# A change to a kernel

A Trainium2 kernel in raw Bass. Each change is traced through the code before it is run; then its result is given, and at the end why.

## The inputs

The reference program's inputs, by name, type and shape:

~~~text
x: float32 [2500, 256]
src: int32 [82500]
dst: int32 [82500]
edge_attr_256: float32 [82500, 256]
L0_gnn_We1: float32 [256, 512]
L0_gnn_be1: float32 [512]
L0_gnn_We2: float32 [512, 256]
L0_gnn_be2: float32 [256]
L0_gnn_Wn1: float32 [256, 512]
L0_gnn_bn1: float32 [512]
L0_gnn_Wn2: float32 [512, 256]
L0_gnn_bn2: float32 [256]
L0_gnn_eps: float32 [1]
~~~

## The kernel

This version passes the check below. Parts that the changes do not touch are left out, as marked.

~~~python
from contextlib import ExitStack
import concourse.bass as bass
from concourse import mybir
ALU = mybir.AluOpType
ACT = mybir.ActivationFunctionType
AX = mybir.AxisListType
F32 = mybir.dt.float32
F32R = mybir.dt.float32r
I32 = mybir.dt.int32
P = 128
NODES = 2500
EDGES = 82500
F = 256
HID = 512
EB = 512
J = EB // P
Q = 32
S = EB // Q
KF = F // P
KH = HID // P
BLOCKS = -(-EDGES // EB)
OVERLAP = BLOCKS * EB - EDGES
WIN = -(-NODES // P)
TAILN = NODES - (WIN - 1) * P
GROUPS = WIN // J
LOOP = (BLOCKS - 4) // 2
LN_EPS = 1e-5
FAR = 8192.0
def gnn_program(nc, x, src, dst, edge, We1, be1, We2, be2, Wn1, bn1, Wn2, bn2, eps, out):
    assert WIN % J == 0 and BLOCKS % 2 == 0 and BLOCKS > P and EB == 4 * P
    ctx = ExitStack()
    with ctx:
        def sb(name, shape, dt=F32):
            return ctx.enter_context(nc.sbuf_tensor(name, shape, dt))
        def bank(name, shape):
            return ctx.enter_context(nc.psum_tensor(name, shape, F32))
        def sem(name):
            return ctx.enter_context(nc.semaphore(name))
        htab = nc.dram_tensor("h_rows", (WIN * P, F), F32, kind="Internal").ap()
        wtab = nc.dram_tensor("windows", (2 * P, 2), I32, kind="Internal").ap()
        h_sb = sb("h_sb", [P, WIN, F])
        acc = sb("acc", [P, WIN, F])
        w1 = {k: [sb(f"w1{k}_{p}", [P, KF, HID], F32R) for p in ("hi", "lo")] for k in ("e", "n")}
        w2 = {k: [sb(f"w2{k}_{p}", [P, KH, F], F32R) for p in ("hi", "lo")] for k in ("e", "n")}
        b1 = {k: sb(f"b1{k}", [P, KH]) for k in ("e", "n")}
        b2 = {k: sb(f"b2{k}", [P, F]) for k in ("e", "n")}
        ep1 = sb("ep1", [P, 1])
# ... lines 48 to 54 left out
        hg = [sb(f"hg{i}", [P, J, F]) for i in range(2)]
# ... lines 56 to 58 left out
        sel = [sb(f"sel{i}", [P, J, P], F32R) for i in range(2)]
        sel_x = sb("sel_x", [P, J, P], F32R)
        node_id = sb("node_id", [P, WIN * P])
        part_id = sb("part_id", [P, 1])
        ident = sb("ident", [P, P])
        dst_i, src_i, dst_f, src_f, dst_far = (
            h_sb[:, 4 * n:4 * n + 4, :].rearrange("p t f -> p (t f)").rearrange("p (c e) -> p c e", c=2)
            for n in range(5))
        dst_i, src_i = dst_i.bitcast(I32), src_i.bitcast(I32)
        lim_f = sb("lim_f", [P, 2, 2])
        lim_i = sb("lim_i", [P, 2, 2], I32)
        win_i = sb("win_i", [P, 2, 2], I32)
        win_n = sb("win_n", [P, 2, 2], I32)
        win_row = sb("win_row", [1, 2 * BLOCKS], I32)
        dst_col = sb("dst_col", [P, BLOCKS, J])
        src_col = sb("src_col", [P, BLOCKS, J], I32)
        idx_now = [sb(f"idx_now{i}", [P, J], I32) for i in range(2)]
        stats = sb("stats", [P, WIN, 6])
        mv = sb("mv", [P, WIN, 2])
# ... lines 78 to 85 left out
        psH = [bank(f"psH{i}", [P, EB]) for i in range(3)]
        psM = [bank(f"psM{q}", [P, 2, F]) for q in range(2)]
        psA = bank("psA", [P, EB])
        H_BANK = [0, 1, 2, 0]
        x_in = [sem(f"x_in{g}") for g in range(GROUPS)]
        src_in = sem("src_in")
        dst_in = sem("dst_in")
# ... lines 93 to 97 left out
        wtab_out = sem("wtab_out")
        wrow_in = sem("wrow_in")
# ... lines 100 to 106 left out
        dst_float = sem("dst_float")
        src_T = sem("src_T")
        dst_T = sem("dst_T")
        src_cols = sem("src_cols")
        dst_cols = sem("dst_cols")
        win_done = sem("win_done")
        ln_var = sem("ln_var")
        ln_sqrt = sem("ln_sqrt")
        ln_z = sem("ln_z")
        acc_relu = sem("acc_relu")
        acc_init = sem("acc_init")
        h_done = sem("h_done")
        eps_done = sem("eps_done")
        whi_done = sem("whi_done")
        wlo_done = sem("wlo_done")
# ... lines 122 to 134 left out
        sel_done = sem("sel_done")
        agg_done = sem("agg_done")
        added = sem("added")
        selx_done = sem("selx_done")
# ... lines 139 to 145 left out
        def staged(t, k):
            return t[:, :, :].rearrange("p a b -> p (a b)").rearrange("p (k h) -> p k h", k=k)
        def rows(t):
            return t.rearrange("(t p) f -> p t f", p=P)
        W1_IN, W2_IN, WN1_IN, WN2_IN = w_in
        FULLN = (WIN - 1) * P
        @block.sync
        def _(sp):
            sp.wait_ge(pads_done, 3)
            last = BLOCKS - 1 - P
            sp.dma_start(src_i[:, 0, :], src[0:P * EB].rearrange("(s e) -> s e", e=EB)).then_inc(src_in, 16)
            sp.dma_start(src_i[0:last, 1, :],
                         src[P * EB:(BLOCKS - 1) * EB].rearrange("(s e) -> s e", e=EB)).then_inc(src_in, 16)
            sp.dma_start(src_i[last:last + 1, 1, :],
                         src[EDGES - EB:EDGES].rearrange("(o e) -> o e", o=1)).then_inc(src_in, 16)
            for g in range(GROUPS):
                full = min((g + 1) * EB, FULLN)
                sp.dma_start(acc[:, g * J:full // P, :], rows(x[g * EB:full, :])).then_inc(x_in[g], 16)
            sp.dma_start(acc[0:TAILN, WIN - 1, :], x[FULLN:NODES, :]).then_inc(x_in[GROUPS - 1], 16)
            def load(par, start):
                for q in range(P // Q):
                    sp.dma_start(e_in[par][q * Q:(q + 1) * Q, :, :],
                                 edge[bass.ds(start, EB), 2 * Q * q:2 * Q * (q + 1)].rearrange(
                                     "(s g) f -> s g f", g=S)).then_inc(e_loaded[par], 16)
            load(0, 0)
            load(1, EB)
            sp.dma_start(dst_i[:, 0, :], dst[0:P * EB].rearrange("(s e) -> s e", e=EB)).then_inc(dst_in, 16)
            sp.dma_start(dst_i[0:last, 1, :],
                         dst[P * EB:(BLOCKS - 1) * EB].rearrange("(s e) -> s e", e=EB)).then_inc(dst_in, 16)
            sp.dma_start(dst_i[last:last + 1, 1, OVERLAP:EB],
                         dst[(BLOCKS - 1) * EB:EDGES].rearrange("(o e) -> o e", o=1)).then_inc(dst_in, 16)
            for g in range(GROUPS):
                sp.wait_ge(h_done, g + 1)
                sp.dma_start(rows(htab[g * EB:(g + 1) * EB, :]), h_sb[:, g * J:(g + 1) * J, :]
                             ).then_inc(htab_out, 16)
            sp.wait_ge(win_done, 2)
            sp.dma_start(wtab.rearrange("(c p) w -> p c w", p=P), win_n[:, :, :]).then_inc(wtab_out, 16)
            sp.wait_ge(wtab_out, 16)
            sp.dma_start(win_row[:, :], wtab[0:BLOCKS, :].rearrange("(o b) w -> o (b w)", o=1)).then_inc(wrow_in, 16)
            with sp.Fori(0, (BLOCKS - 4) // 2) as i:
                for par in range(2):
                    sp.wait_ge(tr_done, 2 * i + par + 1)
# ... lines 188 to 192 left out
            def x_again(g):
                if g < 2:
                    sp.wait_ge(pre_done, 2 * (BLOCKS - 2 + g) + 2)
                if (g + 1) * J < WIN:
                    sp.dma_start(hg[g % 2][:, :, :], rows(x[g * EB:(g + 1) * EB, :])).then_inc(x_back[g % 2], 16)
                else:
                    sp.dma_start(hg[g % 2][:, 0:J - 1, :], rows(x[g * EB:FULLN, :])).then_inc(x_back[g % 2], 16)
                    sp.dma_start(hg[g % 2][0:TAILN, J - 1, :], x[FULLN:NODES, :]).then_inc(x_back[g % 2], 16)
            x_again(0)
            x_again(1)
            for g in range(GROUPS):
                for q in range(2):
                    t0 = g * J + 2 * q
                    sp.wait_ge(pre_done, 2 * (BLOCKS + g) + q + 1)
                    if t0 + 2 < WIN:
                        sp.dma_start(rows(out[t0 * P:(t0 + 2) * P, :]), pre[q][:, :, :]).then_inc(out_done[q], 16)
                    else:
                        sp.dma_start(out[t0 * P:(t0 + 1) * P, :], pre[q][:, 0, :]).then_inc(out_done[q], 16)
                        sp.dma_start(out[(t0 + 1) * P:NODES, :], pre[q][0:TAILN, 1, :]).then_inc(out_done[q], 16)
                if g + 2 < GROUPS:
                    x_again(g + 2)
            sp.wait_ge(out_done[0], 16 * GROUPS)
            sp.wait_ge(out_done[1], 16 * (GROUPS + 1))
        @block.gpsimd
        def _(pool):
            nc.gpsimd.iota(part_id[:, :], [[0, 1]], base=0, channel_multiplier=1,
                           allow_small_or_imprecise_dtypes=True).then_inc(iota_done, 1)
            nc.gpsimd.iota(node_id[:, 0:P], [[1, P]], base=0, channel_multiplier=0,
                           allow_small_or_imprecise_dtypes=True).then_inc(iota_done, 1)
            nc.gpsimd.iota(node_id[:, P:WIN * P], [[1, (WIN - 1) * P]], base=P, channel_multiplier=0,
                           allow_small_or_imprecise_dtypes=True).then_inc(iota_wide, 1)
            def gather(b, rnd, par, wait=True):
                if wait:
                    pool.wait_ge(pre_done, 2 * b - 2)
# ... lines 227 to 234 left out
                        in_offset=bass.IndirectOffsetOnAxis(ap=idx_now[par][:, j:j + 1], axis=0),
                    ).then_inc(gathered[par], 16)
            pool.wait_ge(small_in, 80)
            for g in range(GROUPS):
                pool.wait_ge(acc_relu, g + 1)
                nc.gpsimd.tensor_tensor(
                    h_sb[:, g * J:(g + 1) * J, :], acc[:, g * J:(g + 1) * J, :],
                    b2["e"][:, :].rearrange("p (o f) -> p o f", o=1).to_broadcast([P, J, F]),
                    ALU.add).then_inc(h_done, 1)
            pool.wait_ge(src_cols, 2)
            pool.wait_ge(wlo_done, 2)
            pool.wait_ge(htab_out, 16 * GROUPS)
            gather(0, 0, 0, wait=False)
            gather(1, 0, 1, wait=False)
# ... lines 249 to 252 left out
        def _(pe):
            pe.wait_ge(ident_done, 1)
            def index_T(tab, banks, ready, done):
                pe.wait_ge(ready, 1)
                for c in range(2):
                    for j in range(J):
                        last = nc.tensor.transpose(
                            banks[c][:, j * P:(j + 1) * P], tab[:, c, j * P:(j + 1) * P], ident[:, :])
                    last.then_inc(done, 1)
            def T(g):
                for k in range(KF):
                    if g > 0:
                        pe.wait_ge(nlo_done, 2 * g + k - 1)
                    for j in range(J):
                        last = nc.tensor.transpose(psT[k][:, j * P:(j + 1) * P],
                                                   acc[:, g * J + j, k * P:(k + 1) * P], ident[:, :])
                    last.then_inc(t_done, 1)
            def M1(b, par, kind, first=False):
                hi, lo = w1[kind]
                if kind == "e":
                    pe.wait_ge(elo_done, b + 1)
                else:
                    pe.wait_ge(nlo_done, 2 * (b - BLOCKS) + 2)
                for m in range(KH):
                    if m == 3:
                        pe.wait_ge(hfull_done, 4 * b + 1)
                    elif not first:
                        pe.wait_ge(hfull_done, 4 * b if m == 0 else 4 * b - 3 + m)
                    ps = psH[H_BANK[m]][:, :]
                    c = slice(m * P, (m + 1) * P)
                    for k in range(KF):
                        nc.tensor.matmul(ps, hi[:, k, c], eT_hi[par][:, k, :], start=(k == 0), stop=False)
                        nc.tensor.matmul(ps, hi[:, k, c], eT_lo[par][:, k, :], start=False, stop=False)
                        last = nc.tensor.matmul(ps, lo[:, k, c], eT_hi[par][:, k, :],
                                                start=False, stop=(k == KF - 1))
                    last.then_inc(m1_done, 1)
            def M2(b, par, kind, first=False):
                hi, lo = w2[kind]
                pe.wait_ge(hlo_done, 4 * b + 4)
                for j in range(J):
                    if j % 2 == 0 and not first:
                        pe.wait_ge(pre_done, 2 * b - 1 + j // 2)
                    ps = psM[j // 2][:, j % 2, :]
                    c = slice(j * P, (j + 1) * P)
                    for k in range(KH):
                        nc.tensor.matmul(ps, hid_hi[par][:, k, c], hi[:, k, :], start=(k == 0), stop=False)
                        nc.tensor.matmul(ps, hid_hi[par][:, k, c], lo[:, k, :], start=False, stop=False)
                        last = nc.tensor.matmul(ps, hid_lo[par][:, k, c], hi[:, k, :],
                                                start=False, stop=(k == KH - 1))
                    last.then_inc(m2_done, 1)
            extra = pe.alloc_register("pe_further_windows")
            pe.reg_mov(extra, 0)
            def sum_window(par, s):
                for j in range(J):
                    nc.tensor.matmul(psA[:, 0:F], s[:, j, :], msg_hi[par][:, j, :], start=(j == 0), stop=False)
                    last = nc.tensor.matmul(psA[:, 0:F], s[:, j, :], msg_lo[par][:, j, :],
                                            start=False, stop=(j == J - 1))
                return last
            def AGG(b, par, first=False):
                more = pe.value_load(win_row[0:1, bass.ds(2 * b + 1, 1)], min_val=0, max_val=WIN - 1)
                before = pe.snap(extra, min_val=0, max_val=BLOCKS * WIN)
                pe.wait_ge(mlo_done, 2 * b + 2)
                pe.wait_ge(sel_done, b + 1)
                if not first:
                    pe.wait_ge(added, b)
                    pe.wait_ge(addedx, before + 1)
                sum_window(par, sel[par]).then_inc(agg_done, 1)
                return before, more
            def AGGX(b, par, state):
                before, more = state
                with pe.If(more > 0):
                    with pe.Fori(1, more + 1) as w:
                        pe.wait_ge(added, b + 1)
                        pe.wait_ge(selx_done, before + w)
                        pe.wait_ge(addedx, before + w)
                        sum_window(par, sel_x).then_inc(aggx_done, 1)
                pe.reg_add(extra, extra, more)
            index_T(src_f, [psA[:, :], psH[2][:, :]], src_float, src_T)
            index_T(dst_f, [psM[q][:, :, :].rearrange("p a b -> p (a b)") for q in range(2)],
                    dst_float, dst_T)
            pe.wait_ge(src_cols, 2)
            pe.wait_ge(wlo_done, 1)
            M1(0, 0, "e", first=True)
            M1(1, 1, "e")
            pe.wait_ge(wlo_done, 2)
            pe.wait_ge(dst_cols, 2)
            M2(0, 0, "e", first=True)
            pe.wait_ge(wrow_in, 16)
            M1(2, 0, "e")
            state = AGG(0, 0, first=True)
            M2(1, 1, "e")
# ... lines 344 to 358 left out
            n_all = pe.snap(extra, min_val=0, max_val=BLOCKS * WIN)
            pe.wait_ge(added, BLOCKS)
            pe.wait_ge(addedx, n_all + 1)
            pe.wait_ge(wlo_done, 4)
# ... lines 363 to 372 left out
        def _(act):
# ... lines 374 to 385 left out
            act.dma_start(eps_t[:, :], eps.rearrange("(o f) -> o f", o=1).to_broadcast([P, 1])
                          ).then_inc(small_in, 16)
            def w_hi(w_sem, loads, stage, k, dest):
                act.wait_ge(w_sem, 16 * loads)
                nc.scalar.copy(dest[:, :, :], staged(stage, k)).then_inc(whi_done, 1)
            def E_HI(b, par, first=False):
                act.wait_ge(tr_done, b + 1)
                if not first:
                    act.wait_ge(m1_done, 4 * b - 4)
                nc.scalar.copy(eT_hi[par][:, :, :], eT[:, :, :]).then_inc(ehi_done, 1)
            def NODE_HI(g):
                for k in range(KF):
                    act.wait_ge(t_done, 2 * g + k + 1)
                    act.wait_ge(m1_done, 4 * (BLOCKS + g) - 4)
                    nc.scalar.copy(eT_hi[g % 2][:, k, :], psT[k][:, :]).then_inc(nhi_done, 1)
            def HIDDEN(b, par, kind, first=0):
                if not first:
                    act.wait_ge(m2_done, 4 * b - 4)
                for m in range(KH):
                    act.wait_ge(m1_done, 4 * b + m + 1)
                    nc.scalar.activation(hid_hi[par][:, m, :], psH[H_BANK[m]][:, :], ACT.Relu,
                                         bias=b1[kind][:, m:m + 1])
                    if first < 2 or m >= 2:
                        act.wait_ge(hlo_done, 4 * b + m - 1)
                    nc.scalar.activation(hid[:, m % 2, :], psH[H_BANK[m]][:, :], ACT.Relu,
                                         bias=b1[kind][:, m:m + 1]).then_inc(hfull_done, 1)
            def MSG_HI(b, par):
                for q in range(2):
                    act.wait_ge(pre_done, 2 * b + q + 1)
                    nc.scalar.activation(msg_hi[par][:, 2 * q:2 * q + 2, :], pre[q][:, :, :], ACT.Relu
                                         ).then_inc(mhi_done, 1)
            w_hi(W1_IN, P // Q, hg[0], KF, w1["e"][0])
            w_hi(W2_IN, 1, hg[1], KH, w2["e"][0])
            act.wait_ge(ln_var, 1)
            nc.scalar.activation(std0[:, :], var_e[:, :], ACT.Sqrt).then_inc(ln_sqrt, 1)
            E_HI(0, 0, first=True)
            for g in range(GROUPS):
                act.wait_ge(ln_z, g + 1)
                nc.scalar.activation(acc[:, g * J:(g + 1) * J, :], h_sb[:, g * J:(g + 1) * J, :], ACT.Relu
                                     ).then_inc(acc_relu, 1)
            act.wait_ge(small_in, 80)
            HIDDEN(0, 0, "e", first=2)
            E_HI(1, 1, first=True)
            HIDDEN(1, 1, "e", first=1)
            E_HI(2, 0)
            act.wait_ge(eps_done, 1)
            for g in range(GROUPS):
                act.wait_ge(h_done, g + 1)
                nc.scalar.activation(acc[:, g * J:(g + 1) * J, :], acc[:, g * J:(g + 1) * J, :], ACT.Copy,
                                     scale=ep1[:, 0:1]).then_inc(acc_init, 1)
            MSG_HI(0, 0)
            with act.Fori(0, LOOP) as i:
                for u in range(2):
# ... lines 439 to 445 left out
            MSG_HI(b - 1, 1)
            act.wait_ge(tr_done, BLOCKS)
            act.dma_start(staged(e_in[0], KF), Wn1.rearrange("(k p) h -> p k h", p=P)).then_inc(WN1_IN, 16)
            act.dma_start(staged(e_in[1], KH), Wn2.rearrange("(k p) h -> p k h", p=P)).then_inc(WN2_IN, 16)
            HIDDEN(b + 1, 1, "e")
            MSG_HI(b, 0)
# ... lines 452 to 460 left out
        def _(dve):
            step = [0]
            def chain(ins):
                step[0] += 1
                ins.then_inc(prep, 1)
                dve.wait_ge(prep, step[0])
            nc.vector.memset(src_i[:, 1, :], 0).then_inc(pads_done, 1)
            nc.vector.memset(dst_i[:, 1, :], -1).then_inc(pads_done, 1)
            nc.vector.memset(acc[:, WIN - 1, :], 0.0).then_inc(pads_done, 1)
# ... lines 470 to 472 left out
            def index_float(to, table):
                return nc.vector.tensor_copy(to.rearrange("b c (g s) -> b c g s", s=Q),
                                             table.rearrange("b c (s g) -> b c g s", s=Q))
            def index_cols(banks, col, ready, done):
                for c in range(2):
                    many = min(P, BLOCKS - c * P)
                    dve.wait_ge(ready, c + 1)
                    nc.vector.tensor_copy(col[:, c * P:c * P + many, :],
                                          banks[c].rearrange("p (j b) -> p b j", j=J)[:, 0:many, :]
                                          ).then_inc(done, 1)
            def w_lo(n, stage, k, hi, lo):
                dve.wait_ge(whi_done, n + 1)
                nc.vector.tensor_tensor(lo[:, :, :], staged(stage, k), hi[:, :, :].bitcast(F32), ALU.subtract
                                        ).then_inc(wlo_done, 1)
            def TR(b, rnd, par):
                dve.wait_ge(e_loaded[par], (P // Q) * 16 * (rnd + 1))
                if type(b) is not int or b > 0:
                    dve.wait_ge(elo_done, b)
                nc.vector.transpose(eT[:, :, :].rearrange("p k (g s) -> p g k s", s=Q),
                                    e_in[par][:, :, :].rearrange("p g (k r) -> p g k r", r=Q)
                                    ).then_inc(tr_done, 1)
            def E_LO(b, par, first=False):
                dve.wait_ge(ehi_done, b + 1)
                if not first:
                    dve.wait_ge(m1_done, 4 * b - 4)
                nc.vector.tensor_tensor(eT_lo[par][:, :, :], eT[:, :, :], eT_hi[par][:, :, :].bitcast(F32),
                                        ALU.subtract).then_inc(elo_done, 1)
            def NODE_LO(g):
                for k in range(KF):
                    dve.wait_ge(nhi_done, 2 * g + k + 1)
                    dve.wait_ge(m1_done, 4 * (BLOCKS + g) - 4)
                    nc.vector.tensor_tensor(eT_lo[g % 2][:, k, :], psT[k][:, :],
                                            eT_hi[g % 2][:, k, :].bitcast(F32), ALU.subtract
                                            ).then_inc(nlo_done, 1)
            def HID_LO(b, par, first=False):
                for m in range(KH):
                    dve.wait_ge(hfull_done, 4 * b + m + 1)
                    if m == 0 and not first:
                        dve.wait_ge(m2_done, 4 * b - 4)
                    nc.vector.tensor_tensor(hid_lo[par][:, m, :], hid[:, m % 2, :],
                                            hid_hi[par][:, m, :].bitcast(F32), ALU.subtract).then_inc(hlo_done, 1)
            def MSG(b, rnd, par):
                for q in range(2):
                    dve.wait_ge(m2_done, 4 * b + 2 * q + 2)
                    if q == 0:
                        dve.wait_ge(gathered[par], 16 * J * rnd + 16 * J)
                    nc.vector.tensor_tensor(pre[q][:, :, :], psM[q][:, :, :], hg[par][:, 2 * q:2 * q + 2, :],
                                            ALU.add).then_inc(pre_done, 1)
                for q in range(2):
                    dve.wait_ge(mhi_done, 2 * b + q + 1)
                    nc.vector.scalar_tensor_tensor(msg_lo[par][:, 2 * q:2 * q + 2, :], pre[q][:, :, :], 0.0,
                                                   msg_hi[par][:, 2 * q:2 * q + 2, :].bitcast(F32),
                                                   ALU.max, ALU.subtract).then_inc(mlo_done, 1)
            extra = dve.alloc_register("dve_further_windows")
            dve.reg_mov(extra, 0)
            def select(dest, b, w):
                return nc.vector.tensor_tensor(
                    dest[:, :, :],
                    node_id[:, bass.ds(w * P, P)].rearrange("p (o c) -> p o c", o=1).to_broadcast([P, J, P]),
                    dst_col[:, bass.ds(b, 1), :].rearrange("p o j -> p j o").to_broadcast([P, J, P]),
                    ALU.is_equal)
            def add_window(w):
                a = acc[:, bass.ds(w, 1), :].rearrange("p o f -> p (o f)")
                return nc.vector.tensor_tensor(a, psA[:, 0:F], a, ALU.add)
            def windows(b):
                w_first = dve.value_load(win_row[0:1, bass.ds(2 * b, 1)], min_val=0, max_val=WIN - 1)
                more = dve.value_load(win_row[0:1, bass.ds(2 * b + 1, 1)], min_val=0, max_val=WIN - 1)
                return w_first, more
            further = dve.alloc_register("dve_further_window")
            def window_at(w_first, k):
                dve.reg_add(further, w_first, k)
                return dve.snap(further, min_val=0, max_val=WIN - 1)
            def SEL(b, par, w, first=False):
                w_first, more = w
                if not first:
                    dve.wait_ge(agg_done, b - 1)
                select(sel[par], b, w_first).then_inc(sel_done, 1)
                with dve.If(more > 0):
                    select(sel_x, b, window_at(w_first, 1)).then_inc(selx_done, 1)
            def ADD(b, w):
                w_first, more = w
                dve.wait_ge(agg_done, b + 1)
                add_window(w_first).then_inc(added, 1)
            def ADDX(b, w):
                w_first, more = w
                with dve.If(more > 0):
                    before = dve.snap(extra, min_val=0, max_val=BLOCKS * WIN)
                    with dve.Fori(1, more + 1) as k:
                        dve.wait_ge(aggx_done, before + k)
                        add_window(window_at(w_first, k)).then_inc(addedx, 1)
                        with dve.If(more > k):
                            select(sel_x, b, window_at(w_first, k + 1)).then_inc(selx_done, 1)
                dve.reg_add(extra, extra, more)
            dve.wait_ge(src_in, 48)
            index_float(src_f, src_i).then_inc(src_float, 1)
            for g in range(GROUPS):
                dve.wait_ge(x_in[g], 32 if g == GROUPS - 1 else 16)
                for t in range(g * J, (g + 1) * J):
                    last = nc.vector.bn_stats(stats[:, t, :], acc[:, t, :])
                if g == 0:
                    index_cols([psA[:, :], psH[2][:, :]], src_col, src_T, src_cols)
            chain(last)
            for t in range(WIN):
                last = nc.vector.bn_aggr(mv[:, t, :], stats[:, t, :])
            chain(last)
            nc.vector.tensor_scalar(var_e[:, :], mv[:, :, 1], LN_EPS, None, ALU.add).then_inc(ln_var, 1)
            TR(0, 0, 0)
            w_lo(0, hg[0], KF, *w1["e"])
            w_lo(1, hg[1], KH, *w2["e"])
            dve.wait_ge(dst_in, 48)
            index_float(dst_f, dst_i).then_inc(dst_float, 1)
            dve.wait_ge(ln_sqrt, 1)
            chain(nc.vector.reciprocal(std1[:, :], std0[:, :]))
            chain(nc.vector.tensor_tensor(std1[:, :], std1[:, :], var_e[:, :], ALU.mult))
            chain(nc.vector.tensor_tensor(std1[:, :], std1[:, :], std0[:, :], ALU.add))
            chain(nc.vector.tensor_scalar(std2[:, :], std1[:, :], 0.5, None, ALU.mult))
            chain(nc.vector.reciprocal(rstd[:, :], std2[:, :]))
            E_LO(0, 0, first=True)
            dve.wait_ge(dst_float, 1)
            chain(nc.vector.tensor_scalar(dst_far[:, :, :], dst_f[:, :, :], 0.0, FAR, ALU.is_lt, ALU.mult))
            chain(nc.vector.tensor_tensor(dst_far[:, :, :], dst_far[:, :, :], dst_f[:, :, :], ALU.add))
            nc.vector.tensor_reduce(lim_f[:, :, 0:1], dst_far[:, :, :], AX.X, ALU.min)
            chain(nc.vector.tensor_reduce(lim_f[:, :, 1:2], dst_f[:, :, :], AX.X, ALU.max))
            chain(nc.vector.tensor_copy(lim_i[:, :, :], lim_f[:, :, :]))
            chain(nc.vector.tensor_scalar(win_i[:, :, :], lim_i[:, :, :], 7, None, ALU.arith_shift_right))
            nc.vector.tensor_copy(win_n[:, :, 0:1], win_i[:, :, 0:1]).then_inc(win_done, 1)
            nc.vector.tensor_tensor(win_n[:, :, 1:2], win_i[:, :, 1:2], win_i[:, :, 0:1], ALU.subtract
                                    ).then_inc(win_done, 1)
            dve.wait_ge(dst_T, 2)
            for g in range(GROUPS):
                for t in range(g * J, (g + 1) * J):
                    last = nc.vector.tensor_scalar(h_sb[:, t, :], acc[:, t, :], mv[:, t, 0:1], rstd[:, t:t + 1],
                                                   ALU.subtract, ALU.mult)
                last.then_inc(ln_z, 1)
            dve.wait_ge(small_in, 80)
            nc.vector.tensor_scalar(ep1[:, :], eps_t[:, :], 1.0, None, ALU.add).then_inc(eps_done, 1)
            TR(1, 0, 1)
            HID_LO(0, 0, first=True)
            E_LO(1, 1, first=True)
            index_cols([psM[q][:, :, :].rearrange("p a b -> p (a b)") for q in range(2)],
                       dst_col, dst_T, dst_cols)
            TR(2, 1, 0)
            HID_LO(1, 1, first=True)
            E_LO(2, 0)
            MSG(0, 0, 0)
            nc.vector.memset(mark[:, :], 0.0).then_inc(addedx, 1)
            dve.wait_ge(iota_wide, 1)
            dve.wait_ge(wrow_in, 16)
            dve.wait_ge(acc_init, GROUPS)
            def iteration(b, half, u, first=False):
                if type(b) is not int or b + 1 < BLOCKS:
                    TR(b + 1, half + u, 1 - u)
                w = windows(b - 2)
                SEL(b - 2, u, w, first=first)
                if type(b) is not int or b < BLOCKS:
                    HID_LO(b, u)
                ADD(b - 2, w)
                if type(b) is not int or b + 1 < BLOCKS:
                    E_LO(b + 1, 1 - u)
                if type(b) is not int or b - 1 < BLOCKS:
                    MSG(b - 1, half - 1 + u, 1 - u)
                ADDX(b - 2, w)
# ... lines 635 to 645 left out
            for g in range(GROUPS + 1):
# ... lines 647 to 649 left out
                if g < GROUPS:
                    dve.wait_ge(x_back[g % 2], 16 * (g // 2 + 1 + (g == GROUPS - 1)))
                    xb = hg[g % 2][:, :, :]
                    nc.vector.tensor_tensor(
# ... lines 654 to 665 left out
_INS = ["x", "src", "dst", "edge_attr_256", "L0_gnn_We1", "L0_gnn_be1", "L0_gnn_We2", "L0_gnn_be2",
        "L0_gnn_Wn1", "L0_gnn_bn1", "L0_gnn_Wn2", "L0_gnn_bn2", "L0_gnn_eps"]
def kernel(**inputs):
# ... lines 669 to 674 left out
    for name in _INS:
        a = _np.ascontiguousarray(inputs[name])
        arrays[f"in_{name}_dram"] = a
        args.append(nc.dram_tensor(f"in_{name}_dram", a.shape, _mybir.dt.from_np(a.dtype), kind="ExternalInput").ap())
    args.append(nc.dram_tensor("out_0_dram", (NODES, F), _mybir.dt.float32, kind="ExternalOutput").ap())
# ... lines 680 to 683 left out
~~~

## The check

Each version is built for the chip and then run in the instruction-level simulator with its race detector on. The run must end, and the outputs must be finite and agree with the reference within bounds. A version can fail by a data race, a semaphore race, a deadlock, NaN or inf, wrong values, a read of memory that it has not written, or a refusal by the build. The simulator fills memory that was never written with NaN and refuses most reads of bytes that still belong to an earlier tile.

## Change 1, to the kernel above

~~~diff
--- before.py
+++ after.py
@@ -23,9 +23,10 @@
 WIN = -(-NODES // P)
 TAILN = NODES - (WIN - 1) * P
 GROUPS = WIN // J
+POOL_GROUPS = 3
 LOOP = (BLOCKS - 4) // 2
 LN_EPS = 1e-5
-FAR = 8192.0
+FAR = 8192
 def gnn_program(nc, x, src, dst, edge, We1, be1, We2, be2, Wn1, bn1, Wn2, bn2, eps, out):
     assert WIN % J == 0 and BLOCKS % 2 == 0 and BLOCKS > P and EB == 4 * P
     ctx = ExitStack()
@@ -37,7 +38,8 @@
         def sem(name):
             return ctx.enter_context(nc.semaphore(name))
         htab = nc.dram_tensor("h_rows", (WIN * P, F), F32, kind="Internal").ap()
-        wtab = nc.dram_tensor("windows", (2 * P, 2), I32, kind="Internal").ap()
+        wtab = nc.dram_tensor("windows", (2 * P, 4), I32, kind="Internal").ap()
+        ltab = nc.dram_tensor("smallest", (2 * P,), I32, kind="Internal").ap()
         h_sb = sb("h_sb", [P, WIN, F])
         acc = sb("acc", [P, WIN, F])
         w1 = {k: [sb(f"w1{k}_{p}", [P, KF, HID], F32R) for p in ("hi", "lo")] for k in ("e", "n")}
@@ -61,16 +63,24 @@
         node_id = sb("node_id", [P, WIN * P])
         part_id = sb("part_id", [P, 1])
         ident = sb("ident", [P, P])
-        dst_i, src_i, dst_f, src_f, dst_far = (
+        dst_i = sb("dst_i", [P, 2, EB], I32)
+        dst_f = sb("dst_f", [P, 2, EB])
+        src_i, src_f = (
             h_sb[:, 4 * n:4 * n + 4, :].rearrange("p t f -> p (t f)").rearrange("p (c e) -> p c e", c=2)
-            for n in range(5))
-        dst_i, src_i = dst_i.bitcast(I32), src_i.bitcast(I32)
+            for n in range(2))
+        src_i = src_i.bitcast(I32)
         lim_f = sb("lim_f", [P, 2, 2])
         lim_i = sb("lim_i", [P, 2, 2], I32)
         win_i = sb("win_i", [P, 2, 2], I32)
-        win_n = sb("win_n", [P, 2, 2], I32)
-        win_row = sb("win_row", [1, 2 * BLOCKS], I32)
+        wide = sb("wide", [P, 2, 2])
+        win_t = sb("win_t", [P, 2, 4], I32)
+        lo_mod = sb("lo_mod", [P, 2], I32)
+        win_row = sb("win_row", [1, 4 * BLOCKS], I32)
+        lo_row = sb("lo_row", [P, BLOCKS], I32)
+        in_first = sb("in_first", [P, BLOCKS])
+        in_next = sb("in_next", [P, BLOCKS])
         dst_col = sb("dst_col", [P, BLOCKS, J])
+        mod_col = sb("mod_col", [P, BLOCKS, J])
         src_col = sb("src_col", [P, BLOCKS, J], I32)
         idx_now = [sb(f"idx_now{i}", [P, J], I32) for i in range(2)]
         stats = sb("stats", [P, WIN, 6])
@@ -115,7 +125,8 @@
         ln_z = sem("ln_z")
         acc_relu = sem("acc_relu")
         acc_init = sem("acc_init")
-        h_done = sem("h_done")
+        h_pool = sem("h_pool")
+        h_dve = sem("h_dve")
         eps_done = sem("eps_done")
         whi_done = sem("whi_done")
         wlo_done = sem("wlo_done")
@@ -158,16 +169,16 @@
                          src[P * EB:(BLOCKS - 1) * EB].rearrange("(s e) -> s e", e=EB)).then_inc(src_in, 16)
             sp.dma_start(src_i[last:last + 1, 1, :],
                          src[EDGES - EB:EDGES].rearrange("(o e) -> o e", o=1)).then_inc(src_in, 16)
-            for g in range(GROUPS):
-                full = min((g + 1) * EB, FULLN)
-                sp.dma_start(acc[:, g * J:full // P, :], rows(x[g * EB:full, :])).then_inc(x_in[g], 16)
-            sp.dma_start(acc[0:TAILN, WIN - 1, :], x[FULLN:NODES, :]).then_inc(x_in[GROUPS - 1], 16)
             def load(par, start):
                 for q in range(P // Q):
                     sp.dma_start(e_in[par][q * Q:(q + 1) * Q, :, :],
                                  edge[bass.ds(start, EB), 2 * Q * q:2 * Q * (q + 1)].rearrange(
                                      "(s g) f -> s g f", g=S)).then_inc(e_loaded[par], 16)
             load(0, 0)
+            for g in range(GROUPS):
+                full = min((g + 1) * EB, FULLN)
+                sp.dma_start(acc[:, g * J:full // P, :], rows(x[g * EB:full, :])).then_inc(x_in[g], 16)
+            sp.dma_start(acc[0:TAILN, WIN - 1, :], x[FULLN:NODES, :]).then_inc(x_in[GROUPS - 1], 16)
             load(1, EB)
             sp.dma_start(dst_i[:, 0, :], dst[0:P * EB].rearrange("(s e) -> s e", e=EB)).then_inc(dst_in, 16)
             sp.dma_start(dst_i[0:last, 1, :],
@@ -175,13 +186,21 @@
             sp.dma_start(dst_i[last:last + 1, 1, OVERLAP:EB],
                          dst[(BLOCKS - 1) * EB:EDGES].rearrange("(o e) -> o e", o=1)).then_inc(dst_in, 16)
             for g in range(GROUPS):
-                sp.wait_ge(h_done, g + 1)
+                if g < POOL_GROUPS:
+                    sp.wait_ge(h_pool, g + 1)
+                else:
+                    sp.wait_ge(h_dve, g - POOL_GROUPS + 1)
                 sp.dma_start(rows(htab[g * EB:(g + 1) * EB, :]), h_sb[:, g * J:(g + 1) * J, :]
                              ).then_inc(htab_out, 16)
-            sp.wait_ge(win_done, 2)
-            sp.dma_start(wtab.rearrange("(c p) w -> p c w", p=P), win_n[:, :, :]).then_inc(wtab_out, 16)
-            sp.wait_ge(wtab_out, 16)
-            sp.dma_start(win_row[:, :], wtab[0:BLOCKS, :].rearrange("(o b) w -> o (b w)", o=1)).then_inc(wrow_in, 16)
+            sp.wait_ge(win_done, 4)
+            sp.dma_start(wtab.rearrange("(c p) w -> p c w", p=P), win_t[:, :, :]).then_inc(wtab_out, 16)
+            with nc.allow_non_contiguous_dma(reason="256 numbers, once"):
+                sp.dma_start(ltab.rearrange("(c p) -> p c", p=P), lo_mod[:, :]).then_inc(wtab_out, 16)
+            sp.wait_ge(wtab_out, 32)
+            sp.dma_start(win_row[:, :], wtab[0:BLOCKS, :].rearrange("(o b) w -> o (b w)", o=1)
+                         ).then_inc(wrow_in, 16)
+            sp.dma_start(lo_row[:, :], ltab[0:BLOCKS].rearrange("(o b) -> o b", o=1).to_broadcast([P, BLOCKS])
+                         ).then_inc(wrow_in, 16)
             with sp.Fori(0, (BLOCKS - 4) // 2) as i:
                 for par in range(2):
                     sp.wait_ge(tr_done, 2 * i + par + 1)
@@ -235,12 +254,12 @@
                         in_offset=bass.IndirectOffsetOnAxis(ap=idx_now[par][:, j:j + 1], axis=0),
                     ).then_inc(gathered[par], 16)
             pool.wait_ge(small_in, 80)
-            for g in range(GROUPS):
+            for g in range(POOL_GROUPS):
                 pool.wait_ge(acc_relu, g + 1)
                 nc.gpsimd.tensor_tensor(
                     h_sb[:, g * J:(g + 1) * J, :], acc[:, g * J:(g + 1) * J, :],
                     b2["e"][:, :].rearrange("p (o f) -> p o f", o=1).to_broadcast([P, J, F]),
-                    ALU.add).then_inc(h_done, 1)
+                    ALU.add).then_inc(h_pool, 1)
             pool.wait_ge(src_cols, 2)
             pool.wait_ge(wlo_done, 2)
             pool.wait_ge(htab_out, 16 * GROUPS)
@@ -309,7 +328,7 @@
                                             start=False, stop=(j == J - 1))
                 return last
             def AGG(b, par, first=False):
-                more = pe.value_load(win_row[0:1, bass.ds(2 * b + 1, 1)], min_val=0, max_val=WIN - 1)
+                more = pe.value_load(win_row[0:1, bass.ds(4 * b + 1, 1)], min_val=0, max_val=WIN - 1)
                 before = pe.snap(extra, min_val=0, max_val=BLOCKS * WIN)
                 pe.wait_ge(mlo_done, 2 * b + 2)
                 pe.wait_ge(sel_done, b + 1)
@@ -328,16 +347,16 @@
                         sum_window(par, sel_x).then_inc(aggx_done, 1)
                 pe.reg_add(extra, extra, more)
             index_T(src_f, [psA[:, :], psH[2][:, :]], src_float, src_T)
-            index_T(dst_f, [psM[q][:, :, :].rearrange("p a b -> p (a b)") for q in range(2)],
-                    dst_float, dst_T)
             pe.wait_ge(src_cols, 2)
             pe.wait_ge(wlo_done, 1)
             M1(0, 0, "e", first=True)
+            index_T(dst_f, [psM[q][:, :, :].rearrange("p a b -> p (a b)") for q in range(2)],
+                    dst_float, dst_T)
             M1(1, 1, "e")
             pe.wait_ge(wlo_done, 2)
             pe.wait_ge(dst_cols, 2)
             M2(0, 0, "e", first=True)
-            pe.wait_ge(wrow_in, 16)
+            pe.wait_ge(wrow_in, 32)
             M1(2, 0, "e")
             state = AGG(0, 0, first=True)
             M2(1, 1, "e")
@@ -415,10 +434,10 @@
                     nc.scalar.activation(msg_hi[par][:, 2 * q:2 * q + 2, :], pre[q][:, :, :], ACT.Relu
                                          ).then_inc(mhi_done, 1)
             w_hi(W1_IN, P // Q, hg[0], KF, w1["e"][0])
+            E_HI(0, 0, first=True)
             w_hi(W2_IN, 1, hg[1], KH, w2["e"][0])
             act.wait_ge(ln_var, 1)
             nc.scalar.activation(std0[:, :], var_e[:, :], ACT.Sqrt).then_inc(ln_sqrt, 1)
-            E_HI(0, 0, first=True)
             for g in range(GROUPS):
                 act.wait_ge(ln_z, g + 1)
                 nc.scalar.activation(acc[:, g * J:(g + 1) * J, :], h_sb[:, g * J:(g + 1) * J, :], ACT.Relu
@@ -426,13 +445,16 @@
             act.wait_ge(small_in, 80)
             HIDDEN(0, 0, "e", first=2)
             E_HI(1, 1, first=True)
+            act.wait_ge(eps_done, 1)
+            for g in range(GROUPS):
+                if g < POOL_GROUPS:
+                    act.wait_ge(h_pool, g + 1)
+                else:
+                    act.wait_ge(h_dve, g - POOL_GROUPS + 1)
+                nc.scalar.activation(acc[:, g * J:(g + 1) * J, :], acc[:, g * J:(g + 1) * J, :], ACT.Copy,
+                                     scale=ep1[:, 0:1]).then_inc(acc_init, 1)
             HIDDEN(1, 1, "e", first=1)
             E_HI(2, 0)
-            act.wait_ge(eps_done, 1)
-            for g in range(GROUPS):
-                act.wait_ge(h_done, g + 1)
-                nc.scalar.activation(acc[:, g * J:(g + 1) * J, :], acc[:, g * J:(g + 1) * J, :], ACT.Copy,
-                                     scale=ep1[:, 0:1]).then_inc(acc_init, 1)
             MSG_HI(0, 0)
             with act.Fori(0, LOOP) as i:
                 for u in range(2):
@@ -525,80 +547,81 @@
                                                    ALU.max, ALU.subtract).then_inc(mlo_done, 1)
             extra = dve.alloc_register("dve_further_windows")
             dve.reg_mov(extra, 0)
-            def select(dest, b, w):
+            def select(dest, col, b, start):
                 return nc.vector.tensor_tensor(
                     dest[:, :, :],
-                    node_id[:, bass.ds(w * P, P)].rearrange("p (o c) -> p o c", o=1).to_broadcast([P, J, P]),
-                    dst_col[:, bass.ds(b, 1), :].rearrange("p o j -> p j o").to_broadcast([P, J, P]),
+                    node_id[:, bass.ds(start, P)].rearrange("p (o c) -> p o c", o=1).to_broadcast([P, J, P]),
+                    col[:, bass.ds(b, 1), :].rearrange("p o j -> p j o").to_broadcast([P, J, P]),
                     ALU.is_equal)
             def add_window(w):
                 a = acc[:, bass.ds(w, 1), :].rearrange("p o f -> p (o f)")
                 return nc.vector.tensor_tensor(a, psA[:, 0:F], a, ALU.add)
             def windows(b):
-                w_first = dve.value_load(win_row[0:1, bass.ds(2 * b, 1)], min_val=0, max_val=WIN - 1)
-                more = dve.value_load(win_row[0:1, bass.ds(2 * b + 1, 1)], min_val=0, max_val=WIN - 1)
-                return w_first, more
+                w_first = dve.value_load(win_row[0:1, bass.ds(4 * b, 1)], min_val=0, max_val=WIN - 1)
+                more = dve.value_load(win_row[0:1, bass.ds(4 * b + 1, 1)], min_val=0, max_val=WIN - 1)
+                two = dve.value_load(win_row[0:1, bass.ds(4 * b + 2, 1)], min_val=0, max_val=1)
+                return w_first, more, two
             further = dve.alloc_register("dve_further_window")
             def window_at(w_first, k):
                 dve.reg_add(further, w_first, k)
                 return dve.snap(further, min_val=0, max_val=WIN - 1)
             def SEL(b, par, w, first=False):
-                w_first, more = w
-                if not first:
-                    dve.wait_ge(agg_done, b - 1)
-                select(sel[par], b, w_first).then_inc(sel_done, 1)
+                w_first, more, _ = w
                 with dve.If(more > 0):
-                    select(sel_x, b, window_at(w_first, 1)).then_inc(selx_done, 1)
+                    if not first:
+                        dve.wait_ge(agg_done, b - 1)
+                    select(sel[par], dst_col, b, w_first * P).then_inc(sel_done, 1)
+                    select(sel_x, dst_col, b, window_at(w_first, 1) * P).then_inc(selx_done, 1)
+                with dve.Else():
+                    if not first:
+                        dve.wait_ge(agg_done, b - 1)
+                    select(sel[par], mod_col, b, 0).then_inc(sel_done, 1)
             def ADD(b, w):
-                w_first, more = w
-                dve.wait_ge(agg_done, b + 1)
-                add_window(w_first).then_inc(added, 1)
+                w_first, _, two = w
+                with dve.If(two > 0):
+                    both = ((w_first, in_first), (window_at(w_first, 1), in_next))
+                    dve.wait_ge(agg_done, b + 1)
+                    for w, mask in both:
+                        a = acc[:, bass.ds(w, 1), :].rearrange("p o f -> p (o f)")
+                        last = nc.vector.scalar_tensor_tensor(a, psA[:, 0:F], mask[:, bass.ds(b, 1)], a,
+                                                              ALU.mult, ALU.add)
+                    last.then_inc(added, 1)
+                with dve.Else():
+                    dve.wait_ge(agg_done, b + 1)
+                    add_window(w_first).then_inc(added, 1)
             def ADDX(b, w):
-                w_first, more = w
+                w_first, more, _ = w
                 with dve.If(more > 0):
                     before = dve.snap(extra, min_val=0, max_val=BLOCKS * WIN)
                     with dve.Fori(1, more + 1) as k:
                         dve.wait_ge(aggx_done, before + k)
                         add_window(window_at(w_first, k)).then_inc(addedx, 1)
                         with dve.If(more > k):
-                            select(sel_x, b, window_at(w_first, k + 1)).then_inc(selx_done, 1)
+                            select(sel_x, dst_col, b, window_at(w_first, k + 1) * P).then_inc(selx_done, 1)
                 dve.reg_add(extra, extra, more)
             dve.wait_ge(src_in, 48)
             index_float(src_f, src_i).then_inc(src_float, 1)
+            TR(0, 0, 0)
+            w_lo(0, hg[0], KF, *w1["e"])
+            index_cols([psA[:, :], psH[2][:, :]], src_col, src_T, src_cols)
+            E_LO(0, 0, first=True)
             for g in range(GROUPS):
                 dve.wait_ge(x_in[g], 32 if g == GROUPS - 1 else 16)
                 for t in range(g * J, (g + 1) * J):
                     last = nc.vector.bn_stats(stats[:, t, :], acc[:, t, :])
-                if g == 0:
-                    index_cols([psA[:, :], psH[2][:, :]], src_col, src_T, src_cols)
             chain(last)
             for t in range(WIN):
                 last = nc.vector.bn_aggr(mv[:, t, :], stats[:, t, :])
             chain(last)
             nc.vector.tensor_scalar(var_e[:, :], mv[:, :, 1], LN_EPS, None, ALU.add).then_inc(ln_var, 1)
-            TR(0, 0, 0)
-            w_lo(0, hg[0], KF, *w1["e"])
             w_lo(1, hg[1], KH, *w2["e"])
-            dve.wait_ge(dst_in, 48)
-            index_float(dst_f, dst_i).then_inc(dst_float, 1)
             dve.wait_ge(ln_sqrt, 1)
             chain(nc.vector.reciprocal(std1[:, :], std0[:, :]))
             chain(nc.vector.tensor_tensor(std1[:, :], std1[:, :], var_e[:, :], ALU.mult))
             chain(nc.vector.tensor_tensor(std1[:, :], std1[:, :], std0[:, :], ALU.add))
             chain(nc.vector.tensor_scalar(std2[:, :], std1[:, :], 0.5, None, ALU.mult))
             chain(nc.vector.reciprocal(rstd[:, :], std2[:, :]))
-            E_LO(0, 0, first=True)
-            dve.wait_ge(dst_float, 1)
-            chain(nc.vector.tensor_scalar(dst_far[:, :, :], dst_f[:, :, :], 0.0, FAR, ALU.is_lt, ALU.mult))
-            chain(nc.vector.tensor_tensor(dst_far[:, :, :], dst_far[:, :, :], dst_f[:, :, :], ALU.add))
-            nc.vector.tensor_reduce(lim_f[:, :, 0:1], dst_far[:, :, :], AX.X, ALU.min)
-            chain(nc.vector.tensor_reduce(lim_f[:, :, 1:2], dst_f[:, :, :], AX.X, ALU.max))
-            chain(nc.vector.tensor_copy(lim_i[:, :, :], lim_f[:, :, :]))
-            chain(nc.vector.tensor_scalar(win_i[:, :, :], lim_i[:, :, :], 7, None, ALU.arith_shift_right))
-            nc.vector.tensor_copy(win_n[:, :, 0:1], win_i[:, :, 0:1]).then_inc(win_done, 1)
-            nc.vector.tensor_tensor(win_n[:, :, 1:2], win_i[:, :, 1:2], win_i[:, :, 0:1], ALU.subtract
-                                    ).then_inc(win_done, 1)
-            dve.wait_ge(dst_T, 2)
+            dve.wait_ge(src_T, 2)
             for g in range(GROUPS):
                 for t in range(g * J, (g + 1) * J):
                     last = nc.vector.tensor_scalar(h_sb[:, t, :], acc[:, t, :], mv[:, t, 0:1], rstd[:, t:t + 1],
@@ -606,19 +629,56 @@
                 last.then_inc(ln_z, 1)
             dve.wait_ge(small_in, 80)
             nc.vector.tensor_scalar(ep1[:, :], eps_t[:, :], 1.0, None, ALU.add).then_inc(eps_done, 1)
+            dve.wait_ge(dst_in, 48)
+            index_float(dst_f, dst_i).then_inc(dst_float, 1)
+            for g in range(POOL_GROUPS, GROUPS):
+                dve.wait_ge(acc_relu, g + 1)
+                nc.vector.tensor_tensor(
+                    h_sb[:, g * J:(g + 1) * J, :], acc[:, g * J:(g + 1) * J, :],
+                    b2["e"][:, :].rearrange("p (o f) -> p o f", o=1).to_broadcast([P, J, F]),
+                    ALU.add).then_inc(h_dve, 1)
             TR(1, 0, 1)
             HID_LO(0, 0, first=True)
             E_LO(1, 1, first=True)
             index_cols([psM[q][:, :, :].rearrange("p a b -> p (a b)") for q in range(2)],
                        dst_col, dst_T, dst_cols)
+            dve.wait_ge(dst_float, 1)
+            chain(nc.vector.tensor_scalar(dst_i[:, :, :], dst_i[:, :, :], FAR - 1, None, ALU.bitwise_and))
+            nc.vector.tensor_reduce(lim_f[:, :, 0:1], dst_i[:, :, :], AX.X, ALU.min)
+            chain(nc.vector.tensor_reduce(lim_f[:, :, 1:2], dst_f[:, :, :], AX.X, ALU.max))
+            chain(nc.vector.tensor_copy(lim_i[:, :, :], lim_f[:, :, :]))
+            nc.vector.tensor_scalar(win_i[:, :, :], lim_i[:, :, :], 7, None, ALU.arith_shift_right)
+            chain(nc.vector.tensor_tensor(wide[:, :, 0:1], lim_f[:, :, 1:2], lim_f[:, :, 0:1], ALU.subtract))
+            chain(nc.vector.tensor_scalar(wide[:, :, 1:2], wide[:, :, 0:1], float(P), None, ALU.is_ge))
+            nc.vector.tensor_copy(win_t[:, :, 0:1], win_i[:, :, 0:1]).then_inc(win_done, 1)
+            nc.vector.scalar_tensor_tensor(lo_mod[:, :], win_i[:, :, 0], -float(P), lim_f[:, :, 0],
+                                           ALU.mult, ALU.add).then_inc(win_done, 1)
+            chain(nc.vector.tensor_tensor(wide[:, :, 0:1], win_i[:, :, 1:2], win_i[:, :, 0:1], ALU.subtract))
+            chain(nc.vector.tensor_tensor(wide[:, :, 1:2], wide[:, :, 0:1], wide[:, :, 1:2], ALU.mult))
+            nc.vector.tensor_copy(win_t[:, :, 1:2], wide[:, :, 1:2])
+            nc.vector.memset(win_t[:, :, 3:4], 0).then_inc(win_done, 1)
+            nc.vector.tensor_tensor(win_t[:, :, 2:3], wide[:, :, 0:1], wide[:, :, 1:2], ALU.subtract
+                                    ).then_inc(win_done, 1)
             TR(2, 1, 0)
             HID_LO(1, 1, first=True)
             E_LO(2, 0)
+            dst_ci = dst_i[:, :, :].rearrange("p c e -> p (c e)")[:, 0:BLOCKS * J]
+            col = dst_col[:, :, :].rearrange("p b j -> p (b j)")
+            mod = mod_col[:, :, :].rearrange("p b j -> p (b j)")
+            dve.wait_ge(dst_cols, 2)
+            chain(nc.vector.tensor_copy(dst_ci, col))
+            chain(nc.vector.tensor_scalar(dst_ci, dst_ci, 7, None, ALU.arith_shift_right))
+            chain(nc.vector.scalar_tensor_tensor(mod, dst_ci, -float(P), col, ALU.mult, ALU.add))
+            over = dst_f[:, 0, 0:J]
+            chain(nc.vector.tensor_scalar(over, dst_col[:, BLOCKS - 1, :], 0.0, float(FAR), ALU.is_lt, ALU.mult))
+            chain(nc.vector.tensor_tensor(mod_col[:, BLOCKS - 1, :], mod_col[:, BLOCKS - 1, :], over, ALU.add))
             MSG(0, 0, 0)
             nc.vector.memset(mark[:, :], 0.0).then_inc(addedx, 1)
             dve.wait_ge(iota_wide, 1)
-            dve.wait_ge(wrow_in, 16)
+            dve.wait_ge(wrow_in, 32)
             dve.wait_ge(acc_init, GROUPS)
+            nc.vector.tensor_scalar(in_first[:, :], lo_row[:, :], part_id[:, 0:1], None, ALU.is_le)
+            chain(nc.vector.tensor_scalar(in_next[:, :], lo_row[:, :], part_id[:, 0:1], None, ALU.is_gt))
             def iteration(b, half, u, first=False):
                 if type(b) is not int or b + 1 < BLOCKS:
                     TR(b + 1, half + u, 1 - u)
~~~

### Trace

1. The diff, hunk by hunk.
- Constants: `POOL_GROUPS = 3`; `FAR` becomes an int.
- DRAM: `wtab` is 4 wide, `ltab` is new.
- SBUF: `dst_i` and `dst_f` leave `h_sb`; `wide`, `win_t`, `lo_mod`, `lo_row`, `in_first`, `in_next`, `mod_col` are new; `win_row` doubles.
- Semaphores: `h_done` splits into `h_pool` and `h_dve`.
- SP: `load(0, 0)` goes before x; `win_done` is awaited at 4, `wtab_out` at 32; two DMAs raise `wrow_in`.
- Pool: 3 groups of the h addition.
- PE: stride 4 in `win_row`; the dst transposes follow M1(0); `wrow_in` 32.
- ACT: `E_HI(0)` moves earlier, the `acc_init` loop goes before HIDDEN(1).
- - DVE: `select` takes `col` and `start`, ADD and SEL branch; the prologue is reordered; new window arithmetic.

2. Sizes. BLOCKS = 162, OVERLAP = 444, WIN = 20, GROUPS = 5, TAILN = 68, LOOP = 79. Row `last` = 33 of c=1 is block 161, with 444 pads of -1.

3. Space, bytes per partition.
- `h_sb` and `acc` 40960, weights 32768, b2 2048, `hg` 8192, `sel` and `sel_x` 6144, `node_id` 10240, `ident` 512, `dst_col` and `src_col` 5184, stats and mv 640: 106688.
- From their uses, the undeclared ones: `e_in` 8192, `eT` 4096, `eT_hi` and `eT_lo` 16384, `hid_hi` and `hid_lo` 32768, `hid` 4096, `pre` 4096, msg 16384: 86016. Running sum 192704.
- New: `dst_i` and `dst_f` 8192, `mod_col` 2592, `win_row` 2592, three rows of 648 = 1944: 15320. Sum 208024.
- Small tensors, roughly thirty at 16 to 96 bytes, add about 1300: near 209300. The Trainium skill's SBUF page gives about 208 KiB usable, 212992. It fits by about 3.6 KiB, though some declarations are left out.

4. Do the h_sb aliases still close? `src_i` covers tiles 0-3, `src_f` tiles 4-7. DVE overwrites both in the `ln_z` loop. The PE reads of `src_f` end at `dve.wait_ge(src_T, 2)`. The removed `dst_T` wait protected only dst tiles, which have moved out.

5. Prologue progress.
- DVE: `src_float`, TR(0) (e_loaded, `load(0, 0)` is early), `w_lo(0)` needs whi 1, `index_cols` needs src_T, which needs only ident and src_float. E_LO(0) needs ehi 1; ACT issues it right after the first w_hi, needing tr_done 1.
- `w_lo(1)` needs whi 2, which ACT gives before waiting `ln_var`. `ln_var` is already incremented by DVE. `ln_sqrt`, then ln_z 1..5.
- PE M1(0): m=3 waits hfull 1. ACT reaches HIDDEN(0) after five relus, which need ln_z only. HID_LO(0) comes on DVE after `h_dve`, which needs acc_relu 4 and 5: given by ACT before HIDDEN(0). HIDDEN(0) m=2 waits hlo 1, m=3 hlo 2: DVE is at HID_LO(0). No cycle.

6. Does moving the dst transposes block M1(1)? PE waits `dst_float`, incremented by DVE before TR(1). dst_T reaches 2, and `index_cols` raises dst_cols. M1(1) m=3 waits hfull 5 from HIDDEN(1), which follows the acc_init loop. That loop needs eps_done 1, h_pool 1..3, h_dve 1..2, none of which depends on M1(1). HIDDEN(1) m=0 needs hlo 3; m=1..3 need 4, 5 and 6, supplied by HID_LO(0) and HID_LO(1). Before HID_LO(1), DVE does TR(2), which needs a second load of e_in[0]. SP reaches its loop after win_done 4, issued before TR(2). Its own h waits are already satisfiable. Closed.

7. PSUM. The src transposes use psA and psH[2]; M1(0) waits `src_cols` 2. The dst ones use psM[0] and psM[1]; M2(0) waits `dst_cols` 2. `index_cols` reads bank c only after ready reaches c+1.

8. acc and h races. DVE adds groups 3 and 4 after `acc_relu` 4 and 5 and after `small_in` 80 (b2). ACT rescales each group only after its h_pool or h_dve. SP stores each h group on the matching counter. `acc_init` GROUPS precedes any ADD.

9. Window arithmetic. `bitwise_and` with 8191 leaves 0..2499 and sends -1 to 8191, so the minimum ignores pads. The maximum uses dst_f. `dst_i` was read by `index_float`, awaited by `dst_float`. `wide1 = (max - min >= 128)`; `wide0` is then rewritten as the window difference, after the chained read. more = diff*wide1, two = diff - more. For span below 128 the difference is 0 or 1, so `two` fits max_val=1. Unused rows 34-127 of c=1 hold 63 and -1 in `win_i`, but `wtab[0:BLOCKS]` omits them.

10. Is `win_i`, which is not chained, safely read by the later instructions? The chained `wide` subtraction follows on the same strict FIFO, and two more completions come before its first reader; the Trainium skill's VectorE page says even one intervening DVE operation removes the staleness. win_done gets copy 1, lo_mod 2, memset 3, subtract 4. The unsignalled win_t column 1 precedes memset in the queue, and the final increment follows it too.

11. `lo_mod = -128*win_i + min`: 0..127. SP awaits both stores at 32, then both loads raise wrow_in to 32; PE and DVE wait the full 32, so no partial count matters. `lo_row` is broadcast on the source side, destination elements named once.

12. mod_col. dst_col as int goes into the flat 648 of 1024 elements of dst_i; all 162 blocks were written by index_cols (128 + 34). Shift by 7: -1 gives -1, so mod = 128 - 1 = 127. Would pads then hit node 127? `over` adds 8192 in block 161, giving 8319, which matches none of 0..127. `over` overwrites dst_f[:,0,0:4]; the PE transposes of it ended at dst_T 2, and the reduction was chained. Every RAW here is chained.

13. ADD. For min 120, max 140: w_first 0, lo 120. Partitions 120..127 go to window 0 (`lo <= p`), 0..12 to window 1 (`lo > p`). Disjoint and complete, since the span is below 128. With two=0 and more=0 all are in w_first. With more>0, SEL uses dst_col and ADD takes the Else, then ADDX as before. The inner `w` shadows only the argument, already unpacked. The two writes are to different tiles; `added` is on the last, and the next agg_done follows `added` in PE, ordering the next read of acc.

14. SEL. Both branches wait `agg_done` b-1 and raise sel_done once. sel_x reuse is ordered by ADDX's aggx_done wait. First, middle and last block keep the same counts: sel_done 1, 81, 162.

15. Operand rules. `scalar_tensor_tensor` has one PSUM input, an SBUF tensor and an SBUF [P,1] scalar, all from partition 0. Mixed int32/fp32 streams convert on load; values stay below 2^24. part_id is read after `iota_wide`; its own iota_done wait lies in left-out DVE lines, and ident, already used, is presumably built there. More live DVE registers and `dve.Else` are builder matters not settled by printed lines; `gather` and `kernel` are partly left out and unchanged.

16. Weighing. No fault followed from the lines. The riskiest new access is the masked double update of acc from psA, closed by `dve.wait_ge(agg_done, b + 1)` before and `last.then_inc(added, 1)` after. The residual risk is the build: space within 4 KiB, and registers. The forecast is that the version passes.

Verdict before the run: it passes the check (chance of passing: 80 in 100).

### Result

The version passed the check.

## Why change 1 passed

A near version deadlocked:

~~~text
DeadlockException: Deadlock detected!
simulate(): machine quiescent with 62 timeline(s) still parked — deadlock:
  core 0 I-1654: parked on SemWait { wait: SyncWait { sync_type: semaphore, id: 133, ant_name: Some("ln_var"), wait_mode: sem_ge_imm, wait_value: Some(1), wait_reg: None }, receive_overhead_ns: 8 }
  core 0 I-198: parked on SemWait { wait: SyncWait { sync_type: semaphore, id: 136, ant_name: Some("acc_relu"), wait_mode: sem_ge_imm, wait_value: Some(1), wait_reg: None }, receive_overhead_ns: 35 }
[cut]
~~~

From that version to this one:

~~~diff
--- before.py
+++ after.py
@@ -435,8 +435,8 @@
                                          ).then_inc(mhi_done, 1)
             w_hi(W1_IN, P // Q, hg[0], KF, w1["e"][0])
+            E_HI(0, 0, first=True)
             w_hi(W2_IN, 1, hg[1], KH, w2["e"][0])
             act.wait_ge(ln_var, 1)
             nc.scalar.activation(std0[:, :], var_e[:, :], ACT.Sqrt).then_inc(ln_sqrt, 1)
-            E_HI(0, 0, first=True)
             for g in range(GROUPS):
                 act.wait_ge(ln_z, g + 1)
~~~

The riskiest move is on the Vector queue. `E_LO(0, 0, first=True)` now stands before the `bn_stats` loop, so it precedes the instruction that raises `ln_var`. It waits `dve.wait_ge(ehi_done, b + 1)`, which is `ehi_done` 1. The line that keeps this right is `E_HI(0, 0, first=True)`, moved on the Scalar queue to before `act.wait_ge(ln_var, 1)`. It needs only `tr_done` 1, which `TR(0, 0, 0)` gives earlier.

The near version leaves `E_HI(0, 0, first=True)` after that wait and the Sqrt. The Scalar engine waits for `ln_var`, the Vector engine for `ehi_done`, and neither can reach its increment.

The message shows the first half: `ln_var` parked at 1, a wait that only the Scalar code has. The park on `acc_relu` at 1 follows from it: that is the Pool's first trip, whose increment comes from Scalar activations behind the stuck wait. The Vector's park on `ehi_done` falls in the cut part, so it is likely rather than shown.

The kernel before the change was safe with the late `E_HI` because its `E_LO(0, 0, first=True)` came after `ln_var` and the `ln_sqrt` wait. The deciding rule comes from the code: each queue runs its waits in order, and the two orders must not close a cycle.

On a chip. No chip run of this version is shown, and a pass in the simulator leaves that open.

The trace in hindsight. The forecast was right. Step 5 decided it: `E_LO(0)` needs `ehi_done` 1, and "ACT issues it right after the first w_hi, needing tr_done 1", before the `ln_var` wait. Step 16 instead named the masked update of `acc` as riskiest.

Step 3 is false in a detail: small tensors "at 16 to 96 bytes"; `ep1` and `part_id` are 4 bytes per partition and `lo_mod` is 8. Its other sums recount correctly: 106688, 86016, 15320 and 208024. Its sizes for undeclared tensors and its count of small ones are estimates. Step 10 miscounts: after the chained `wide` subtraction only one more chained completion, the `is_ge`, comes before the first reader of `win_i`, not two more. Its conclusion holds.

Step 15 left `dve.Else` and register use open and presumed the `iota_done` wait in left-out lines. The pass settles the build doubts, space included, and shows no race on `part_id` in the simulator.

To carry over. When work is moved ahead of an instruction that raises a semaphore, list what the moved work waits for, and check that its producer's queue does not wait for that same semaphore first. Here `E_LO` moved ahead of `ln_var`, so `E_HI` had to move ahead of the wait for `ln_var`.
